# Handover between the two passes: the last first-layer group's moment and root arithmetic moves from the vector engine to GpSimd, and GpSimd's work at the start of the second pass is reordered

A Trainium2 kernel in raw Bass, reviewed for correctness before it was run.

## The reference

~~~python
import numpy as np
import jax
import jax.numpy as jnp
def _softmax(x, axis=-1):
    return jax.nn.softmax(x, axis=axis)
def _gelu(x):
    return jax.nn.gelu(x, approximate=True)
def _silu(x):
    return jax.nn.silu(x)
def _sigmoid(x):
    return jax.nn.sigmoid(x)
def _layernorm(x, axis=-1, eps=1e-05):
    m = jnp.mean(x, axis=axis, keepdims=True)
    v = jnp.var(x, axis=axis, keepdims=True)
    return (x - m) / jnp.sqrt(v + eps)
def _scatter_add(tgt, idx, src, axis=0):
    return tgt.at[idx].add(src)
def _segment_sum(src, seg, n):
    return jax.ops.segment_sum(src, seg, n)
kernel_name = 'mk_adj_resnorm_d2_adj_r2_8fed75'
def setup_inputs(seed: int=0):
    np.random.seed(seed)
    _w = jnp.asarray
    def _rec_inputs():
        import jax
        import jax.numpy as jnp
        _gk = jax.random.key(seed)
        x = -0.0005207 + 1.001 * jax.random.normal(jax.random.fold_in(_gk, 1), (8192, 128), jnp.float32)
        _a = jax.random.bernoulli(jax.random.fold_in(_gk, 2), 0.000976562, (8192, 8192))
        _a = jnp.logical_or(_a, jnp.eye(8192, dtype=bool))
        _af = _a.astype(jnp.float32)
        _af = _af * jax.random.uniform(jax.random.fold_in(_gk, 3), (8192, 8192), jnp.float32, 0.05, 1)
        adj = _af
        return (x, adj)
    x, adj = _rec_inputs()
    def _L0_gnn_setup():
        import jax, jax.numpy as jnp
        import numpy as np
        IN_DIM = 128
        OUT_DIM = 128
        N = 8192
        key = jax.random.key(seed)
        k_x, k_adj, k_w, k_b = jax.random.split(key, 4)
        x = jax.random.normal(k_x, (N, IN_DIM), dtype=jnp.float32)
        adj = jax.random.uniform(k_adj, (N, N), dtype=jnp.float32)
        bound = 1.0 / np.sqrt(2 * IN_DIM)
        W = jax.random.uniform(k_w, (OUT_DIM, 2 * IN_DIM), dtype=jnp.float32, minval=-bound, maxval=bound)
        b = jax.random.uniform(k_b, (OUT_DIM,), dtype=jnp.float32, minval=-bound, maxval=bound)
        return {'x': x, 'adj': adj, 'W': W, 'b': b}
    _L0_gnn_all = _L0_gnn_setup()
    _L0_gnn_in = {k: v for k, v in _L0_gnn_all.items() if k in ('W', 'b')}
    del _L0_gnn_all
    def _L1_gnn_setup():
        import jax, jax.numpy as jnp
        import numpy as np
        ALPHA = 0.1
        N, F = (8192, 128)
        key = jax.random.key(seed)
        k1, k2, k3 = jax.random.split(key, 3)
        x = jax.random.normal(k1, (N, F), dtype=jnp.float32)
        adj = jax.random.uniform(k2, (N, N), dtype=jnp.float32)
        h = jax.random.normal(k3, (N, F), dtype=jnp.float32)
        return {'x': x, 'adj': adj, 'h': h}
    _L1_gnn_all = _L1_gnn_setup()
    _L1_gnn_in = {k: v for k, v in _L1_gnn_all.items() if k in ('h',)}
    del _L1_gnn_all
    return {'x': x, 'adj': adj, 'L0_gnn_W': _L0_gnn_in['W'], 'L0_gnn_b': _L0_gnn_in['b'], 'L1_gnn_h': _L1_gnn_in['h']}
def reference(x, adj, L0_gnn_W, L0_gnn_b, L1_gnn_h):
    import jax
    import jax.numpy as jnp
    def _L0_gnn_ref(x, adj, W, b):
        import jax, jax.numpy as jnp
        import numpy as np
        IN_DIM = 128
        OUT_DIM = 128
        N = 8192
        h_N = jnp.matmul(adj, x)
        h_cat = jnp.concatenate([x, h_N], axis=-1)
        out = jnp.maximum(jnp.einsum('nd,od->no', h_cat, W) + b, 0.0)
        return out
    def _L1_gnn_ref(x, adj, h):
        import jax, jax.numpy as jnp
        import numpy as np
        ALPHA = 0.1
        N, F = (8192, 128)
        return (1.0 - ALPHA) * (adj @ x) + ALPHA * h
    x = _layernorm(x + _L0_gnn_ref(x, adj, L0_gnn_W, L0_gnn_b), axis=-1)
    x = _layernorm(x + _L1_gnn_ref(x, adj, L1_gnn_h), axis=-1)
    return x
_drawn_inputs = setup_inputs
def setup_inputs(seed=0):
    import zlib
    import numpy as np
    out = dict(_drawn_inputs(seed))
    spreads = {}
    factors = {}
    for name, (base, spread) in spreads.items():
        noise = np.random.default_rng([zlib.crc32(name.encode()), seed]).standard_normal(out[name].shape)
        drawn = base * np.exp(spread * noise) if base else spread * noise
        out[name] = jnp.asarray(drawn.astype(out[name].dtype))
    for name, factor in factors.items():
        out[name] = (out[name] * factor).astype(out[name].dtype)
    return out
~~~

## The kernel before

This version passed the check below.

~~~python
from contextlib import ExitStack
import concourse.bass as bass
from concourse import mybir
F32 = mybir.dt.float32
F32R = mybir.dt.float32r
ALU = mybir.AluOpType
ACT = mybir.ActivationFunctionType
P = 128
NODES = 8192
FEAT = 128
GROUP = 512
GROUPS = NODES // GROUP
SUPERS = 8
PER_SUPER = GROUPS // SUPERS
LAG = GROUPS // 2
LAG_SUPER = SUPERS // 2
BLOCKS = GROUP // P
TILES = GROUPS
UNIT = 2 * GROUP
RAW_SLOTS = 4
SPLIT_SLOTS = 4
CHUNKS = 4
EPS = 1e-5
ALPHA = 0.1
CHAIN = 12
def second_pass_tiles(sup):
    return list(range((sup + LAG_SUPER if sup < LAG_SUPER else sup) * PER_SUPER, TILES))
class Body:
    def __init__(self, layer, sup, n, prev):
        self.layer, self.sup, self.n, self.prev = layer, sup, n, prev
        first = sup * PER_SUPER
        self.shared, self.extra = [], []
        if layer == 0:
            self.g = n
            own = list(range(first, TILES))
            self.shared = list(range(first))
            if sup < LAG_SUPER:
                self.base = n * (2 * TILES)
                self.stores = n
            else:
                self.extra = list(range(first - LAG, first))
                self.base = n * (2 * TILES + 2 * LAG) + (-LAG * 2 * LAG)
                self.stores = n * 2 + -LAG
        else:
            self.g = n - GROUPS
            own = second_pass_tiles(sup)
            before = PASS1_UNITS + sum(PER_SUPER * 2 * len(second_pass_tiles(s)) for s in range(sup))
            self.base = n * (2 * len(own)) + (before - (GROUPS + first) * 2 * len(own))
        self.tiles = ([("own", j) for j in own[:-2]] + [("shared", j) for j in self.shared[:-2]]
                      + [("extra", j) for j in self.extra] + [("shared", j) for j in self.shared[-2:]]
                      + [("own", j) for j in own[-2:]])
        self.units = 2 * len(self.tiles)
        self.after_extra = self.units - 8
        self.after_shared = self.units - 4
        self.late = layer == 1 and sup > 0
        if layer == 1:
            self.first2 = (self.base - PASS1_UNITS) // 2
    def slot(self, t):
        return t % RAW_SLOTS if self.layer == 0 else RING[(self.first2 + t) % len(RING)]
    def loaded(self, t):
        if self.layer == 0:
            return self.base * (16 // (2 * RAW_SLOTS)) + 16 * (t // RAW_SLOTS + 2)
        rounds = (self.first2 + t) // len(RING) + 1
        if self.slot(t) >= RAW_SLOTS:
            return 16 * rounds
        return 16 * (1 + PASS1_UNITS // (2 * RAW_SLOTS) + rounds)
PASS1_UNITS = GROUPS * 2 * TILES + (GROUPS - LAG) * 2 * LAG
PARTIAL_STORES = GROUPS + (GROUPS - LAG)
UNITS = PASS1_UNITS + sum(PER_SUPER * 2 * len(second_pass_tiles(s)) for s in range(SUPERS))
RING = [4, 5, 6, 7, 8, 9, 0, 1, 10, 2, 3]
DEPTH = 4
def turns(eng, run, last_apart=False):
    for n in range(PER_SUPER):
        run(Body(0, 0, n, 0 if n else None))
    for sup in range(1, SUPERS - 1 if last_apart else SUPERS):
        with eng.Fori(sup * PER_SUPER, (sup + 1) * PER_SUPER) as n:
            run(Body(0, sup, n, 0))
    if last_apart:
        for n in range(GROUPS - PER_SUPER, GROUPS):
            run(Body(0, SUPERS - 1, n, 0))
    for n in range(GROUPS, 2 * GROUPS):
        run(Body(1, (n - GROUPS) // PER_SUPER, n, 1 if n > GROUPS else 0))
def positive(value):
    return not isinstance(value, int) or value > 0
def resnorm_kernel(nc, xp, xt, at, w, bias, ht, out, partial):
    ctx = ExitStack()
    with ctx:
        def sb(name, shape, dt=F32):
            return ctx.enter_context(nc.sbuf_tensor(name, shape, dt))
        def sem(name):
            return ctx.enter_context(nc.semaphore(name))
        y1 = sb("y1", [P, NODES], F32R)
        y2 = sb("y2", [P, NODES], F32R)
        y1f, y2f = (t[:, :].bitcast(F32) for t in (y1, y2))
        raw = sb("raw", [P, RAW_SLOTS, 2 * UNIT])
        a1 = sb("a1", [P, SPLIT_SLOTS, UNIT], F32R)
        a2 = sb("a2", [P, SPLIT_SLOTS, UNIT], F32R)
        a1f = a1[:, :, :].bitcast(F32)
        wt = sb("wt", [P, 2, FEAT])
        biasb = sb("biasb", [P, FEAT])
        side = sb("side", [P, GROUP])
        ident = side[:, :P]
        hT = sb("hT", [P, GROUP])
        sumT = sb("sumT", [P, GROUP])
        part = sb("part", [P, GROUP])
        xs = sb("xs", [P, GROUP])
        res = sb("res", [P, GROUP])
        nrm = sb("nrm", [P, GROUP])
        stats = sb("stats", [P, BLOCKS, 6])
        small = sb("small", [P, 15, BLOCKS])
        (msum, mdif, m2, nmean, within, half, between, var, root, inv, square, term, factor, rstd, shift) = (
            small[:, k, :] for k in range(15))
        with nc.sbuf_tensor("xparts", [P, GROUPS, 2, GROUP], F32R) as xparts:
            pass
        spare = sb("spare", [P, GROUPS // 2, 2 * UNIT])
        parts_in = [spare[:, GROUPS // 2 - 1, k * GROUP:(k + 1) * GROUP] for k in range(DEPTH)]
        xf = xparts[:, :, :, :].bitcast(F32)
        xflat = xf.rearrange("p g h c -> p (g h c)")
        acc = ctx.enter_context(nc.psum_tensor("acc", [P, 2 * GROUP], F32))
        acc2 = ctx.enter_context(nc.psum_tensor("acc2", [P, GROUP], F32))
        acc1 = ctx.enter_context(nc.psum_tensor("acc1", [P, GROUP], F32))
        z = ctx.enter_context(nc.psum_tensor("z", [P, GROUP], F32))
        const_loaded = sem("const_loaded")
        ident_zero = sem("ident_zero")
        ident_ready = sem("ident_ready")
        slot_loaded = [sem(f"slot_loaded{k}") for k in range(len(RING))]
        x1_ready = sem("x1_ready")
        x2_ready = sem("x2_ready")
        a1_ready = sem("a1_ready")
        a2_ready = sem("a2_ready")
        units_used = sem("units_used")
        xt_loaded = sem("xt_loaded")
        h_loaded = sem("h_loaded")
        xs_ready = sem("xs_ready")
        sum0_ready = sem("sum0_ready")
        sum1_ready = sem("sum1_ready")
        z_ready = sem("z_ready")
        chain = sem("chain")
        biased = sem("biased")
        root_ready = sem("root_ready")
        norm_ready = sem("norm_ready")
        y1_ready = sem("y1_ready")
        y2_ready = sem("y2_ready")
        part_ready = sem("part_ready")
        part_stored = sem("part_stored")
        part_loaded = [sem(f"part_loaded{k}") for k in range(DEPTH)]
        mid_loaded = sem("mid_loaded")
        mid_added = sem("mid_added")
        mid_ready = sem("mid_ready")
        out_stored = [sem(f"out_stored{k}") for k in range(DEPTH)]
        last_stored = sem("last_stored")
        block = ctx.enter_context(nc.Block())
        def half_of(slot, half_):
            cols = slice(half_ * UNIT, (half_ + 1) * UNIT)
            return raw[:, slot, cols] if slot < RAW_SLOTS else spare[:, slot - RAW_SLOTS, cols]
        def norm_buffer(n):
            return (res, nrm, hT, part)[n % DEPTH]
        def moment_steps(eng, n):
            def step3():
                eng.wait_ge(chain, n * CHAIN + 2)
                eng.tensor_tensor(msum, stats[:, :, 1], stats[:, :, 4], ALU.add)
                eng.tensor_tensor(mdif, stats[:, :, 1], stats[:, :, 4], ALU.subtract)
                eng.tensor_tensor(m2, stats[:, :, 2], stats[:, :, 5], ALU.add).then_inc(chain, 1)
            def step4():
                eng.wait_ge(chain, n * CHAIN + 3)
                eng.tensor_scalar(nmean, msum, -0.5, None, ALU.mult)
                eng.tensor_scalar(within, m2, 1.0 / FEAT, EPS, ALU.mult, ALU.add)
                eng.tensor_scalar(half, mdif, 0.5, None, ALU.mult).then_inc(chain, 1)
            def step5():
                eng.wait_ge(chain, n * CHAIN + 4)
                eng.tensor_tensor(between, half, half, ALU.mult).then_inc(chain, 1)
            def step6():
                eng.wait_ge(chain, n * CHAIN + 5)
                eng.tensor_tensor(var, within, between, ALU.add).then_inc(chain, 1)
            return [step3, step4, step5, step6]
        def root_steps(eng, n):
            def step8():
                eng.wait_ge(chain, n * CHAIN + 7)
                eng.tensor_tensor(square, inv, inv, ALU.mult).then_inc(chain, 1)
            def step9():
                eng.wait_ge(chain, n * CHAIN + 8)
                eng.tensor_tensor(term, square, var, ALU.mult).then_inc(chain, 1)
            def step10():
                eng.wait_ge(chain, n * CHAIN + 9)
                eng.tensor_scalar(factor, term, -0.5, 1.5, ALU.mult, ALU.add).then_inc(chain, 1)
            def step11():
                eng.wait_ge(chain, n * CHAIN + 10)
                eng.tensor_tensor(rstd, factor, inv, ALU.mult).then_inc(chain, 1)
            def step12():
                eng.wait_ge(chain, n * CHAIN + 11)
                eng.tensor_tensor(shift, nmean, rstd, ALU.mult).then_inc(chain, 1)
            return [step8, step9, step10, step11, step12]
        def chunk(tile, c, part_):
            return tile[:, c * (GROUPS // CHUNKS):(c + 1) * (GROUPS // CHUNKS), part_, :]
        def blocks(tile):
            return tile[:, :].rearrange("p (b f) -> p b f", b=BLOCKS)
        @block.sync
        def _(sp):
            for c in range(CHUNKS):
                sp.dma_start(raw[:, c, :], xp[c]).then_inc(slot_loaded[c], 16)
            ahead = [(g - GROUPS, j) for g in range(GROUPS, 2 * GROUPS)
                     for _, j in Body(1, (g - GROUPS) // PER_SUPER, g, 1).tiles]
            def second_pass_load(i):
                slot = RING[i % len(RING)]
                if i >= len(RING):
                    sp.wait_ge(a2_ready, PASS1_UNITS + 2 * (i - len(RING)) + 2)
                elif slot < RAW_SLOTS:
                    sp.wait_ge(a2_ready, PASS1_UNITS - 2 * (RAW_SLOTS - slot) + 2)
                else:
                    done = last_turn.tiles.index(("shared", 2 * (slot - RAW_SLOTS) + 1))
                    sp.wait_ge(units_used, last_turn.base + 2 * done + 2)
                tile = at[ahead[i][0], ahead[i][1]]
                place = raw[:, slot, :] if slot < RAW_SLOTS else spare[:, slot - RAW_SLOTS, :]
                sp.dma_start(place, tile).then_inc(slot_loaded[slot], 16)
            last_turn = Body(0, SUPERS - 1, GROUPS - 1, 0)
            early = RING.index(0)
            def turn(b):
                if b.layer == 1:
                    for t in range(len(b.tiles)):
                        if b.first2 + t >= early:
                            second_pass_load(b.first2 + t)
                    return
                for t, (kind, j) in enumerate(b.tiles):
                    tile = at[b.n + -LAG, j] if kind == "extra" else at[b.g, j]
                    sp.lower_val(tile.offset * 4)
                    if isinstance(b.n, int) and b.n == 0 and t < RAW_SLOTS:
                        sp.wait_ge(x2_ready, t + 1)
                    else:
                        sp.wait_ge(a2_ready, b.base + (2 * t - 2 * RAW_SLOTS + 2))
                    sp.dma_start(raw[:, b.slot(t), :], tile).then_inc(slot_loaded[b.slot(t)], 16)
                    if isinstance(b.n, int) and b.n == GROUPS - 1 and t >= 7 and t % 2 == 1 and (t - 7) // 2 < early:
                        second_pass_load((t - 7) // 2)
            turns(sp, turn, last_apart=True)
            for n in (2 * GROUPS - 2, 2 * GROUPS - 1):
                sp.wait_ge(norm_ready, n + 1)
                sp.dma_start(out[n - GROUPS], blocks(norm_buffer(n))).then_inc(last_stored, 16)
            sp.wait_ge(last_stored, 2 * 16)
        @block.scalar
        def _(act):
            for c in range(CHUNKS):
                act.wait_ge(slot_loaded[c], 16)
                act.activation(chunk(xparts, c, 0), raw[:, c, :].rearrange("p (g c) -> p g c", g=GROUPS // CHUNKS),
                               ACT.Copy).then_inc(x1_ready, 1)
            def sum0_out(n):
                act.activation(sumT[:, :], acc[:, bass.ds(n % 2 * GROUP, GROUP)], ACT.Copy).then_inc(sum0_ready, 1)
            def root_step(n):
                act.wait_ge(chain, n * CHAIN + 6)
                act.activation(root, var, ACT.Sqrt).then_inc(root_ready, 1)
            def norm_step(n, layer, halves=(0, 1)):
                for half_ in halves:
                    if half_ == 0:
                        act.wait_ge(chain, n * CHAIN + CHAIN)
                        if layer == 0 and positive(n):
                            act.wait_ge(y2_ready, n)
                    before, after = (res, nrm) if layer == 0 else (norm_buffer(n), norm_buffer(n))
                    for k in range(half_ * BLOCKS // 2, (half_ + 1) * BLOCKS // 2):
                        last = act.activation(blocks(after)[:, k, :], blocks(before)[:, k, :], ACT.Identity,
                                              bias=shift[:, k:k + 1], scale=rstd[:, k:k + 1])
                if halves[-1] == 1:
                    last.then_inc(norm_ready, 1)
            def y1_step(n):
                act.wait_ge(norm_ready, n + 1)
                act.activation(y1[:, bass.ds(n * GROUP, GROUP)], nrm[:, :], ACT.Copy).then_inc(y1_ready, 1)
            def turn(b):
                prev = b.n + -1
                for u in range(b.units):
                    if u % 2 == 0:
                        act.wait_ge(slot_loaded[b.slot(u // 2)], b.loaded(u // 2))
                    if not (isinstance(b.n, int) and b.n == 0 and u < SPLIT_SLOTS):
                        act.wait_ge(units_used, b.base + (u - SPLIT_SLOTS + 1))
                    act.activation(a1[:, u % SPLIT_SLOTS, :], half_of(b.slot(u // 2), u % 2),
                                   ACT.Copy).then_inc(a1_ready, 1)
                    if u == 2 and b.prev == 0:
                        act.wait_ge(units_used, b.base)
                        if positive(prev):
                            act.wait_ge(z_ready, prev)
                        sum0_out(prev)
                    if b.shared and not b.extra and u == b.after_shared + 2:
                        act.wait_ge(units_used, b.base + b.after_shared)
                        act.wait_ge(part_stored, b.stores * 16)
                        act.activation(part[:, :], acc1[:, :], ACT.Copy).then_inc(part_ready, 1)
                    if b.prev == 0:
                        if u == (13 if b.layer == 0 else 8):
                            root_step(prev)
                        for half_ in range(2):
                            if u == (18 if b.layer == 0 else 10) + half_:
                                norm_step(prev, 0, halves=(half_,))
                        if u == (20 if b.layer == 0 else 11):
                            y1_step(prev)
                    if b.late:
                        if u == 1:
                            root_step(b.n + -2)
                        for half_ in range(2):
                            if u == min(3 + half_, b.units - 1):
                                norm_step(b.n + -2, 1, halves=(half_,))
            turns(act, turn)
            root_step(2 * GROUPS - 2)
            norm_step(2 * GROUPS - 2, 1)
            root_step(2 * GROUPS - 1)
        @block.vector
        def _(dve):
            for c in range(CHUNKS):
                dve.wait_ge(x1_ready, c + 1)
                dve.tensor_tensor(chunk(xparts, c, 1), raw[:, c, :].rearrange("p (g c) -> p g c", g=GROUPS // CHUNKS),
                                  chunk(xf, c, 0), ALU.subtract).then_inc(x2_ready, 1)
            def sum1_out(n):
                dve.wait_ge(part_loaded[n % DEPTH], (n - GROUPS) // DEPTH * 16 + 16)
                dve.tensor_tensor(sumT[:, :], acc[:, bass.ds(n % 2 * GROUP, GROUP)], parts_in[n % DEPTH],
                                  ALU.add).then_inc(sum1_ready, 1)
            def steps(n, layer, late=False, hurry=False):
                def done(ins):
                    ins.then_inc(chain, 1)
                def bias_step():
                    if positive(n):
                        dve.wait_ge(norm_ready, n)
                    dve.wait_ge(const_loaded, 32)
                    dve.wait_ge(z_ready, n + 1)
                    dve.tensor_tensor(blocks(res), blocks(z), biasb[:, :].unsqueeze(1).broadcast_to([P, BLOCKS, FEAT]),
                                      ALU.add).then_inc(biased, 1)
                def step1():
                    dve.wait_ge(xs_ready, n + 1)
                    if layer == 0:
                        dve.wait_ge(biased, n + 1)
                        done(dve.scalar_tensor_tensor(res[:, :], res[:, :], 0.0, xs[:, :], ALU.max, ALU.add))
                    else:
                        dve.wait_ge(chain, n * CHAIN)
                        if n - GROUPS < DEPTH:
                            dve.wait_ge(y2_ready, GROUPS)
                            dve.wait_ge(part_stored, PARTIAL_STORES * 16)
                        else:
                            dve.wait_ge(out_stored[n % DEPTH], (n - GROUPS) // DEPTH * 16)
                        dve.wait_ge(z_ready, n + 1)
                        done(dve.scalar_tensor_tensor(norm_buffer(n)[:, :], z[:, :], 1.0 - ALPHA, xs[:, :], ALU.mult, ALU.add))
                def step2():
                    dve.wait_ge(chain, n * CHAIN + 1)
                    source = res if layer == 0 else norm_buffer(n)
                    for k in range(BLOCKS):
                        last = dve.bn_stats(stats[:, k, :], blocks(source)[:, k, :])
                    done(last)
                def split_step():
                    dve.wait_ge(y1_ready, n + 1)
                    at_n = bass.ds(n * GROUP, GROUP)
                    dve.tensor_tensor(y2[:, at_n], nrm[:, :], y1f[:, at_n], ALU.subtract).then_inc(y2_ready, 1)
                def step7():
                    dve.wait_ge(root_ready, n + 1)
                    done(dve.reciprocal(inv, root))
                if hurry:
                    return ([(4, bias_step), (5, step1), (6, step2)] + list(zip((7, 7, 7, 7), moment_steps(dve, n)))
                            + [(9, step7)] + list(zip((9, 9, 9, 9, 9), root_steps(dve, n))) + [(12, split_step)])
                if layer == 0:
                    return ([(7, bias_step), (8, step1), (9, step2)] + list(zip((10, 11, 11, 12), moment_steps(dve, n)))
                            + [(14, step7)] + list(zip((15, 15, 16, 16, 17), root_steps(dve, n))) + [(21, split_step)])
                return [(1, step7)] if late else [(3, step1), (4, step2)]
            def turn(b):
                prev = b.n + -1
                todo = steps(prev, b.prev, hurry=b.layer == 1 and b.prev == 0) if b.prev is not None else []
                if b.late:
                    todo = steps(b.n + -2, 1, late=True) + todo
                for u in range(b.units):
                    dve.wait_ge(a1_ready, b.base + (u + 1))
                    dve.tensor_tensor(a2[:, u % SPLIT_SLOTS, :],
                                      half_of(b.slot(u // 2), u % 2),
                                      a1f[:, u % SPLIT_SLOTS, :], ALU.subtract).then_inc(a2_ready, 1)
                    for when, step in todo:
                        if min(when, b.units - 1) == u:
                            step()
                    if u == 1 and b.prev == 1:
                        dve.wait_ge(units_used, b.base)
                        dve.wait_ge(z_ready, prev)
                        sum1_out(prev)
                    if b.extra and u == b.after_extra + 1:
                        dve.wait_ge(units_used, b.base + b.after_extra)
                        dve.wait_ge(mid_loaded, (b.n - LAG) * 16 + 16)
                        dve.tensor_tensor(part[:, :], acc2[:, :], part[:, :], ALU.add).then_inc(mid_added, 1)
                    if b.extra and u == b.after_extra + 2:
                        dve.wait_ge(mid_added, b.n - (LAG - 1))
                        dve.wait_ge(h_loaded, b.n * 32 + (16 - LAG * 32))
                        dve.scalar_tensor_tensor(part[:, :], hT[:, :], ALPHA / (1.0 - ALPHA), part[:, :],
                                                 ALU.mult, ALU.add).then_inc(mid_ready, 1)
                    if b.extra and u == b.after_shared + 2:
                        dve.wait_ge(units_used, b.base + b.after_shared)
                        dve.wait_ge(h_loaded, b.n * 32 + (32 - LAG * 32))
                        dve.wait_ge(part_stored, b.stores * 16 + 16)
                        dve.scalar_tensor_tensor(part[:, :], hT[:, :], ALPHA / (1.0 - ALPHA), acc1[:, :],
                                                 ALU.mult, ALU.add).then_inc(part_ready, 1)
            turns(dve, turn)
            dve.wait_ge(units_used, UNITS)
            dve.wait_ge(z_ready, 2 * GROUPS - 1)
            sum1_out(2 * GROUPS - 1)
            n = 2 * GROUPS - 1
            for _, step in steps(n - 1, 1, late=True):
                step()
            for step in root_steps(dve, n - 1):
                step()
            for _, step in steps(n, 1):
                step()
            for step in moment_steps(dve, n):
                step()
            for _, step in steps(n, 1, late=True):
                step()
            for step in root_steps(dve, n):
                step()
            dve.wait_ge(chain, n * CHAIN + CHAIN)
            for k in range(BLOCKS):
                rows = blocks(norm_buffer(n))[:, k, :]
                last = dve.tensor_scalar(rows, rows, rstd[:, k:k + 1], shift[:, k:k + 1], ALU.mult, ALU.add)
            last.then_inc(norm_ready, 1)
        @block.tensor
        def _(pe):
            def x_parts(step):
                cols = slice(step % BLOCKS * FEAT, (step % BLOCKS + 1) * FEAT)
                return xparts[:, step // BLOCKS, 0, cols], xparts[:, step // BLOCKS, 1, cols]
            def y_parts(step):
                cols = slice(step * FEAT, (step + 1) * FEAT)
                return y1[:, cols], y2[:, cols]
            def three(dst, parts, slot, half_, first, last):
                w1, w2 = parts
                cols = slice(half_ * GROUP, (half_ + 1) * GROUP)
                pe.matmul(dst, w1, a1[:, slot, cols], start=first, stop=False)
                pe.matmul(dst, w2, a1[:, slot, cols], start=False, stop=False)
                return pe.matmul(dst, w1, a2[:, slot, cols], start=False, stop=last)
            def epilogue(n, layer):
                if layer == 0:
                    pe.wait_ge(const_loaded, 32)
                    pe.wait_ge(xt_loaded, n * 16 + 16)
                    pe.wait_ge(sum0_ready, n + 1)
                    for k in range(BLOCKS):
                        rows = slice(k * P, (k + 1) * P)
                        pe.matmul(z[:, rows], side[:, rows], wt[:, 0, :], start=True, stop=False)
                        last = pe.matmul(z[:, rows], sumT[:, rows], wt[:, 1, :], start=False, stop=True)
                else:
                    pe.wait_ge(ident_ready, 1)
                    pe.wait_ge(sum1_ready, n - (GROUPS - 1))
                    for k in range(BLOCKS):
                        rows = slice(k * P, (k + 1) * P)
                        last = pe.transpose(z[:, rows], sumT[:, rows], ident)
                last.then_inc(z_ready, 1)
            def turn(b):
                own = acc[:, bass.ds(b.n % 2 * GROUP, GROUP)]
                for t, (kind, j) in enumerate(b.tiles):
                    if isinstance(b.n, int) and b.n == 0 and j % (TILES // CHUNKS) == 0:
                        pe.wait_ge(x2_ready, j // (TILES // CHUNKS) + 1)
                    if kind == "shared" and j == b.shared[0]:
                        pe.wait_ge(y2_ready, b.shared[-1])
                        pe.wait_ge(part_ready, b.n - 1)
                    if kind == "shared" and j == b.shared[-1]:
                        pe.wait_ge(y2_ready, len(b.shared))
                    if b.layer == 1 and isinstance(b.n, int):
                        if t == 0:
                            pe.wait_ge(y2_ready, GROUPS - 1)
                        if j == GROUPS - 1:
                            pe.wait_ge(y2_ready, GROUPS)
                    for half_ in range(2):
                        u = 2 * t + half_
                        slot = u % SPLIT_SLOTS
                        pe.wait_ge(a2_ready, b.base + (u + 1))
                        for s in range(2):
                            step = j * BLOCKS + 2 * half_ + s
                            sub = (half_, s)
                            if kind == "extra":
                                last = three(acc2[:, :], y_parts(step), slot, s,
                                             (j, sub) == (b.extra[0], (0, 0)), (j, sub) == (b.extra[-1], (1, 1)))
                                continue
                            last = three(own, x_parts(step) if b.layer == 0 else y_parts(step), slot, s,
                                         (t, sub) == (0, (0, 0)), (t, sub) == (len(b.tiles) - 1, (1, 1)))
                            if kind == "shared":
                                last = three(acc1[:, :], y_parts(step), slot, s,
                                             (j, sub) == (b.shared[0], (0, 0)), (j, sub) == (b.shared[-1], (1, 1)))
                        last.then_inc(units_used, 1)
                    if b.prev == 1 - t:
                        epilogue(b.n + -1, b.prev)
            turns(pe, turn)
            pe.wait_ge(chain, (2 * GROUPS - 2) * CHAIN + 1)
            epilogue(2 * GROUPS - 1, 1)
        @block.gpsimd
        def _(pool):
            pool.dma_start(wt[:, :, :], w).then_inc(const_loaded, 16)
            pool.dma_start(biasb[:, :], bias).then_inc(const_loaded, 16)
            pool.memset(part[:, :], 0.0).then_inc(part_ready, 1)
            pool.wait_ge(part_ready, 1)
            for g in range(PER_SUPER):
                pool.dma_start(partial[g], part[:, :]).then_inc(part_stored, 16)
            pool.wait_ge(x2_ready, CHUNKS)
            def turn(b):
                first = isinstance(b.n, int) and b.n == 0
                at_g = bass.ds(b.g * GROUP, GROUP)
                if b.layer == 0:
                    if not first:
                        pool.wait_ge(z_ready, b.n)
                    pool.dma_start(side[:, :], xt[:, at_g]).then_inc(xt_loaded, 16)
                    if b.extra:
                        pool.dma_start(hT[:, :], ht[:, bass.ds(b.n * GROUP + -LAG * GROUP, GROUP)]).then_inc(h_loaded, 16)
                        pool.wait_ge(part_stored, b.stores * 16)
                        pool.dma_start(part[:, :], partial[b.n + -LAG]).then_inc(mid_loaded, 16)
                        pool.wait_ge(mid_ready, b.n - (LAG - 1))
                    if not first:
                        pool.wait_ge(chain, b.n * CHAIN + (1 - CHAIN))
                    pool.tensor_tensor(xs[:, :], xflat[:, bass.ds(b.g * (2 * GROUP), GROUP)],
                                       xflat[:, bass.ds(b.g * (2 * GROUP) + GROUP, GROUP)], ALU.add).then_inc(xs_ready, 1)
                    if b.extra:
                        pool.dma_start(partial[b.n + -LAG], part[:, :]).then_inc(part_stored, 16)
                        pool.dma_start(hT[:, :], ht[:, at_g]).then_inc(h_loaded, 16)
                    if b.shared:
                        pool.wait_ge(part_ready, b.n)
                        pool.dma_start(partial[b.g], part[:, :]).then_inc(part_stored, 16)
                else:
                    if b.late:
                        for step in root_steps(pool, b.n - 2):
                            step()
                    if isinstance(b.n, int) and b.n == GROUPS:
                        pool.wait_ge(z_ready, GROUPS)
                        pool.memset(ident, 0.0).then_inc(ident_zero, 1)
                        pool.wait_ge(ident_zero, 1)
                        pool.affine_select(out=ident, in_=ident, compare_op=ALU.not_equal, fill=1.0,
                                           base=0, pattern=[[-1, P]], channel_multiplier=1).then_inc(ident_ready, 1)
                        pool.wait_ge(part_stored, PARTIAL_STORES * 16)
                        pool.wait_ge(units_used, PASS1_UNITS)
                        for n in range(GROUPS, GROUPS + DEPTH - 1):
                            load_part(n)
                    else:
                        pool.wait_ge(sum1_ready, b.n - GROUPS)
                    if b.n + DEPTH - 1 < 2 * GROUPS:
                        load_part(b.n + DEPTH - 1)
                    if b.prev == 1:
                        for step in moment_steps(pool, b.n - 1):
                            step()
                    pool.wait_ge(chain, b.n * CHAIN + (1 - CHAIN))
                    if isinstance(b.n, int) and b.n == GROUPS:
                        pool.wait_ge(y2_ready, GROUPS)
                    pool.tensor_tensor(xs[:, :], y1f[:, at_g], y2f[:, at_g], ALU.add).then_inc(xs_ready, 1)
                    if b.late:
                        store(b.n - 2)
            def load_part(n):
                pool.dma_start(parts_in[n % DEPTH], partial[n - GROUPS]).then_inc(part_loaded[n % DEPTH], 16)
            def store(n):
                pool.wait_ge(norm_ready, n + 1)
                pool.dma_start(out[n - GROUPS], blocks(norm_buffer(n))).then_inc(out_stored[n % DEPTH], 16)
            turns(pool, turn)
            for n in range(2 * GROUPS - DEPTH, 2 * GROUPS):
                pool.wait_ge(out_stored[n % DEPTH], (GROUPS // DEPTH - (n >= 2 * GROUPS - 2)) * 16)
def kernel(x, adj, L0_gnn_W, L0_gnn_b, L1_gnn_h):
    import numpy as np
    import concourse.bacc as bacc
    from concourse.bass_utils import run_bass_kernel_spmd
    x, adj, w, b, h = (np.asarray(a) for a in (x, adj, L0_gnn_W, L0_gnn_b, L1_gnn_h))
    c = np.ascontiguousarray
    arrays = {
        "xp": c(x.reshape(CHUNKS, -1, P, FEAT).transpose(0, 2, 1, 3)).reshape(CHUNKS, P, -1),
        "xt": c(x.T),
        "ht": c(h.T),
        "at": c(adj.reshape(GROUPS, GROUP, TILES, BLOCKS, P).transpose(0, 2, 4, 3, 1)).reshape(
            GROUPS, TILES, P, BLOCKS * GROUP),
        "w": c(w.reshape(FEAT, 2, FEAT).transpose(2, 1, 0)),
        "bias": c(np.broadcast_to(b, (P, FEAT))),
    }
    nc = bacc.Bacc("TRN2", target_bir_lowering=False, num_devices=1)
    ins = {k: nc.dram_tensor(k, a.shape, mybir.dt.from_np(a.dtype), kind="ExternalInput").ap()
           for k, a in arrays.items()}
    out = nc.dram_tensor("out", (NODES, FEAT), F32, kind="ExternalOutput").ap()
    partial = nc.dram_tensor("partial", (GROUPS, P, GROUP), F32).ap()
    resnorm_kernel(nc, ins["xp"], ins["xt"], ins["at"], ins["w"], ins["bias"], ins["ht"],
                   out.rearrange("(g b p) f -> g p b f", g=GROUPS, b=BLOCKS), partial)
    r = run_bass_kernel_spmd(nc, [arrays], core_ids=[0])
    return r.results[0]["out"]
~~~

## The change

At the start of the second pass the vector engine must split adjacency tiles and also run the whole layernorm chain of group 15. The change leaves it only the bias, residual, statistics, reciprocal and split steps, and gives the small moment and root steps to GpSimd, which already runs them for second-layer groups. GpSimd now issues its partial-sum loads first, then builds the identity, then runs the chain for group 15. This should shorten the vector engine's critical path where the second pass waits for the last rows of y.

~~~diff
--- before.py
+++ after.py
@@ -344,10 +344,9 @@
                 def step7():
                     dve.wait_ge(root_ready, n + 1)
                     done(dve.reciprocal(inv, root))
                 if hurry:
-                    return ([(4, bias_step), (5, step1), (6, step2)] + list(zip((7, 7, 7, 7), moment_steps(dve, n)))
-                            + [(9, step7)] + list(zip((9, 9, 9, 9, 9), root_steps(dve, n))) + [(12, split_step)])
+                    return [(4, bias_step), (5, step1), (6, step2), (9, step7), (12, split_step)]
                 if layer == 0:
                     return ([(7, bias_step), (8, step1), (9, step2)] + list(zip((10, 11, 11, 12), moment_steps(dve, n)))
                             + [(14, step7)] + list(zip((15, 15, 16, 16, 17), root_steps(dve, n))) + [(21, split_step)])
                 return [(1, step7)] if late else [(3, step1), (4, step2)]
@@ -507,23 +506,26 @@
                     if b.late:
                         for step in root_steps(pool, b.n - 2):
                             step()
                     if isinstance(b.n, int) and b.n == GROUPS:
-                        pool.wait_ge(z_ready, GROUPS)
-                        pool.memset(ident, 0.0).then_inc(ident_zero, 1)
-                        pool.wait_ge(ident_zero, 1)
-                        pool.affine_select(out=ident, in_=ident, compare_op=ALU.not_equal, fill=1.0,
-                                           base=0, pattern=[[-1, P]], channel_multiplier=1).then_inc(ident_ready, 1)
                         pool.wait_ge(part_stored, PARTIAL_STORES * 16)
                         pool.wait_ge(units_used, PASS1_UNITS)
                         for n in range(GROUPS, GROUPS + DEPTH - 1):
                             load_part(n)
                     else:
                         pool.wait_ge(sum1_ready, b.n - GROUPS)
                     if b.n + DEPTH - 1 < 2 * GROUPS:
                         load_part(b.n + DEPTH - 1)
-                    if b.prev == 1:
-                        for step in moment_steps(pool, b.n - 1):
+                    if b.n == GROUPS:
+                        pool.wait_ge(z_ready, GROUPS)
+                        pool.memset(ident, 0.0).then_inc(ident_zero, 1)
+                        pool.wait_ge(ident_zero, 1)
+                        pool.affine_select(out=ident, in_=ident, compare_op=ALU.not_equal, fill=1.0,
+                                           base=0, pattern=[[-1, P]], channel_multiplier=1).then_inc(ident_ready, 1)
+                    for step in moment_steps(pool, b.n - 1):
+                        step()
+                    if b.n == GROUPS:
+                        for step in root_steps(pool, b.n - 1):
                             step()
                     pool.wait_ge(chain, b.n * CHAIN + (1 - CHAIN))
                     if isinstance(b.n, int) and b.n == GROUPS:
                         pool.wait_ge(y2_ready, GROUPS)
~~~

## The check

The check is the build for the chip, then a run in the instruction-level simulator with its race detector on. The run must end, and the outputs must be finite and agree with the reference within bounds. The ways it can end:

A. it passes
B. a data race: two accesses to the same memory (SBUF, PSUM or DRAM) that nothing orders, a PSUM bank conflict among them
C. a semaphore race: a wait that different increments can meet, or an increment or clear that is not ordered with a wait and can change what the wait sees
D. deadlock or hang: instructions wait on each other for ever, whether the build finds the cycle, the simulator stops, or the run times out
E. NaN or inf turns up in an output or on the way
F. wrong values: finite, but they differ from the reference by more than the check allows
G. a read of memory that was never written or still holds another tile's data, or an access out of bounds
H. the build refuses the kernel: no space, an operand or instruction that the hardware rules do not allow, or a check of the builder such as low-precision accumulation
I. the chip stops the program with an error

## The review, before the run

**Chain counts, group 15 (base 180).** DVE step1 gives 181 and step2 gives 182. Pool steps 3 to 6 wait for 182 to 185 and give 183 to 186. ACT `root_step(15)` waits for 186, and DVE step7 waits for `root_ready` 16 and gives 187. Pool steps 8 to 12 give 188 to 192, and `norm_step` waits for 192. Every value has one producer and the producers are strictly sequential, so there is no semaphore ambiguity.

**Deadlock.** Pool needs `z_ready` 16, which PE gives after t=1 of turn 16. DVE runs step2 at u=6, and ACT blocks at u=8 for 186, which needs only Pool. DVE step7 at u=9 needs a1 unit 9, which ACT issues before blocking again at u=10. PE asks for `y2_ready` 16 only at j=15, u=14. The split runs at u=12. No cycle.

**Scratch in `small` and `stats`.** Group 14's DVE uses end by chain 180. ACT's reads of `shift` and `rstd` for group 14 are covered by `dve.wait_ge(norm_ready, n)` in `bias_step`, ahead of chain 182. Group 16's `step1` waits for chain 192. Safe.

**`b.prev` guard removed.** In layer 1 `prev` is 0 or 1 and `b.n` is always a Python int. `moment_steps(pool, b.n - 1)` therefore means group 15 at n=16 and is unchanged later. Pool already runs these operations in layer 1, so legality and numerics do not change.

**Identity.** `side` is still overwritten only after `z_ready` 16, and PE still waits for `ident_ready`. Safe.

**Partial loads: the doubtful place.** `spare` reuses the bytes of `xparts`. `parts_in[k]` is `spare[:, 7, k*512:(k+1)*512]`, which is `xparts` group 14 for k=0,1 and group 15 for k=2,3. `load_part(18)` and `load_part(19)` therefore overwrite both halves of x group 15.

The readers of group 15 are PE, covered by `pool.wait_ge(units_used, PASS1_UNITS)`, and Pool's own `pool.tensor_tensor(xs[:, :], xflat[...], ...)` in turn 15. That instruction announces completion only through `xs_ready` 16, and only DVE step1(15), at u=5 of turn 16, waits for it.

Before the change, Pool ran `memset(ident)` and `pool.wait_ge(ident_zero, 1)` ahead of the loads. Pool work completes in order on each core, so that wait also proved xs(15) finished. The change moves both below the loads.

The waits now standing between the read and the loads are:
- `part_ready` 15 comes from DVE at u=46 of turn 15. It follows a store and an h load that Pool merely issued after xs(15).
- `part_stored` 24*16 counts DMA stores of `part`, none of which reads xs.
- `units_used` PASS1_UNITS leads back to DVE work that has waited only for `xs_ready` 15.

None carries the completion of xs(15). Group 14 is safe, because Pool waited for chain 169, which follows `xs_ready` 15.

What remains is program order on Pool, from a compute instruction to a DMA issued later. The Trainium skill's PSUM page says a sequencer waits for earlier instructions to be dispatched, not to complete. Its GPSIMD page says consecutive Pool instructions are no barrier between the eight cores. The kernel itself follows this rule elsewhere: `pool.wait_ge(part_ready, 1)` stands between the first memset and its DMA, and same-engine chain steps all wait.

In simulated time the read probably finishes several units earlier, so values would come out right. A detector that asks for ordering should still report the read of `xflat` group 15 against the DMA write into `spare[:, 7, 1024:2048]`. The escape is a detector that counts issue order on one engine as enough.

The place that deserves least trust is the `load_part` calls now ahead of any wait that covers xs(15).

A 0.35, B 0.55, C 0.02, D 0.03, E 0.01, F 0.02, G 0.01, H 0.01, I 0.00.

Forecast: B

## The result

The version failed with a data race.

~~~text
RaceCondition: Single-core race (core 0)
WRITE(spare) without proper synchronization with prior op READ(xparts) which is Pool instruction #85, but this WRITE is only synchronized with Pool instructions through #78. The current op is SDMA packets on SWDGE queue 0 (qPoolDynamic) engines 0,1,2,3,4,5,6,7,8,9,10,11,12,13,14,15 (#68 on engine 0).
Prior Instruction I-12031 :  PL TensorTensor out=[dt.float32@xs_set:[[512, 128], [1, 512]]] in=[dt.float32@xparts_set:R[Pool_tmp_12036][[16384, 128], [1, 512]], dt.float32@xparts_set:R[Pool_tmp_12042][[16384, 128], [1, 512]]] op=AluOpType.add  update:S[xs_ready]++1
Current Instruction I-12058 :  PL DMACopy out=[dt.float32@spare_set+15360:[[16384, 128], [1, 512]]] in=[dt.float32@partial_set+131072:[[512, 128], [1, 512]]] queue=qPoolDynamic mode=Copy oob_is_err=True cce_op=AluOpType.bypass single_packet=False ant_dge_precooked=False  update:S[part_loaded2]+=16
~~~

## The repair

A later version passed the same check. Against the failing version:

~~~diff
--- before.py
+++ after.py
@@ -509,6 +509,7 @@
                     if isinstance(b.n, int) and b.n == GROUPS:
                         pool.wait_ge(part_stored, PARTIAL_STORES * 16)
                         pool.wait_ge(units_used, PASS1_UNITS)
+                        pool.wait_ge(xs_ready, GROUPS)
                         for n in range(GROUPS, GROUPS + DEPTH - 1):
                             load_part(n)
                     else:
~~~

## Why

The fault is that a partial-sum load overwrites part of `xparts` before anything proves that GpSimd has finished its last read there.

**The shared bytes.** `xparts` is allocated in a `with` block that closes at once, and `spare` then takes the same memory. `parts_in[k]` is `spare[:, GROUPS // 2 - 1, k * GROUP:(k + 1) * GROUP]`. A row of `spare` holds 8 × 2048 = 16384 floats, so k=2 starts at 7 × 2048 + 2 × 512 = 15360. Group 15 of `xparts` starts at 15 × 1024 = 15360, the same place.

**The two instructions.** The message names a write to `spare_set+15360`, read from `partial_set+131072`, that updates `part_loaded2`. One entry of `partial` is 128 × 512 = 65536 floats, so this is `partial[2]`, which is `load_part(18)`. The prior operation is the GpSimd add that increments `xs_ready`. The add of turn 15 is the one that reads group 15.

**Missing order.** That add announces its completion only through `xs_ready` 16. Until the loads, GpSimd waits on these:
- `part_ready` 15, from the vector engine at u=46 of turn 15;
- `part_stored` 24 × 16, from stores of `part`;
- `units_used` at `PASS1_UNITS`, from the tensor engine.

None of the engines behind these increments has waited for `xs_ready` 16. The vector engine first does so in step1 of group 15, in turn 16. The second h load and the stores come after the add in GpSimd's code, but issuing them does not show that the add has completed.

The last covered add is that of turn 14. In turn 15 GpSimd waits for `chain` 169, given by step1 of group 14, which waited for `xs_ready` 15. From the add of turn 14 to that of turn 15 GpSimd issues three DMAs, then three more, then the add, seven instructions in all. The gap from #78 to #85 is also seven. The absolute numbers are not derived here.

This also fits `load_part(16)` and `load_part(17)` drawing no report. They overwrite group 14, whose add is covered.

**Why the older version passed.** It ran `pool.memset(ident, 0.0)` and `pool.wait_ge(ident_zero, 1)` before the loads. The memset follows the add on the same engine, so waiting for its completion also covered the add. The wait on `z_ready` there was no cover, because `z` of group 15 depends on `sum0_ready` 16 and not on `xs_ready` 16. The change moved the memset and its wait below the loads, and the incidental cover went with them.

**The repair.** `pool.wait_ge(xs_ready, GROUPS)` stands after the `units_used` wait and before the first load. `xs_ready` rises once per turn, so 16 means that the adds of turns 0 to 15 are complete. The seventeenth increment comes from GpSimd itself, later in its own code. The wait cannot deadlock, since the add it names is earlier in the same stream. It orders the true read before the true write, so it cures the fault. `load_part(19)`, issued a few lines later, is covered by the same wait.

The moved moment and root steps, the shorter `hurry` list and the dropped `b.prev` guard are unchanged in the passing version, so they are not the fault. Moving the identity block matters only because its `ident_zero` wait left the loads' path. Had that block stayed above the loads, the same order would be expected (not run).

The evidence does not settle whether the read and the write ever overlapped in simulated time. The report concerns missing order.

## On a chip

Harm is possible but unlikely: the add would sum fresh partial sums in place of x for group 15 and give wrong values with no error, yet by the code it can start around u=42 of turn 15, while the loads wait for the end of that turn's units and a further DMA store. The Trainium skill's GPSIMD Engine Reference says the completion of one Pool instruction does not hold back the next. No chip run is shown.

## The review in hindsight

The review forecast B and named the pair of accesses the tool reported. The deciding step was to work out which x group each `parts_in` slot overlays, then to name the tensor engine and GpSimd's own `xflat` add as readers of group 15. It then asked of each wait ahead of the loads whether it descends from `xs_ready` 16, and found that none does.

It also saw that the `ident_zero` wait, now below the loads, had covered the add, and that group 14 was safe through chain 169. The report bears this out, since it names `part_loaded2` and not an earlier load. Its stated escape, that issue order on one engine might count for a DMA, was closed by the run: the detector does not count it. It left out one reader of group 15, the vector engine's first split of x, which `pool.wait_ge(x2_ready, CHUNKS)` already covers; no other flaw shows.

## What to carry to other kernels

When a block that contains a wait is moved, list what that wait covered besides its own purpose; a wait on a later compute instruction of the same engine may be the only proof that an earlier read has finished. Before a DMA into memory that overlays another buffer, list every reader and writer of the old buffer, the issuing engine's own instructions included, and find a completion wait for each. A DMA issued later on the same engine is not ordered after that engine's earlier compute, so wait on the semaphore that the compute increments.
